# A change to a kernel

A Trainium2 kernel in raw Bass. Each change is traced through the code before it is run; then its result is given, and at the end why.

## The inputs

From the reference program:

~~~python
kernel_name = 'mk_decoder_preln_d1_seqx_r4_d37e57'
~~~

The reference program's inputs, by name, type and shape:

~~~text
x: float32 [4, 1024, 256]
ctx_1024: float32 [4, 77, 256]
L0_attn_time_decay: float32 [64]
L0_attn_time_first: float32 [64]
L0_attn_W_key: float32 [64, 256]
L0_attn_W_value: float32 [64, 256]
L0_attn_W_output: float32 [256, 64]
L0_attn_W_shift: float32 [256, 256]
L0_attn_shift_gate: float32 [256]
L0_attn_ln_w: float32 [256]
L0_attn_ln_b: float32 [256]
L0_xattn_wq: float32 [256, 256]
L0_xattn_bq: float32 [256]
L0_xattn_wk: float32 [256, 256]
L0_xattn_bk: float32 [256]
L0_xattn_wv: float32 [256, 256]
L0_xattn_bv: float32 [256]
L0_xattn_wo: float32 [256, 256]
L0_xattn_bo: float32 [256]
L0_ffn_Wg: float32 [16, 256]
L0_ffn_bg: float32 [16]
L0_ffn_Wgu: float32 [16, 256, 512]
L0_ffn_bgu: float32 [16, 512]
L0_ffn_Wd: float32 [16, 256, 256]
L0_ffn_bd: float32 [16, 256]
~~~

## The kernel

This version passes the check below. Parts that the changes do not touch are left out, as marked.

~~~python
from contextlib import ExitStack
import concourse.bass as bass
from concourse import mybir
ALU = mybir.AluOpType
ACT = mybir.ActivationFunctionType
AX = mybir.AxisListType
F32 = mybir.dt.float32
F16 = mybir.dt.float16
I32 = mybir.dt.int32
U32 = mybir.dt.uint32
ds = bass.ds
P = 128
D = 256
DC = D // P
B, T, KEYS = 4, 1024, 77
NTOK = B * T
TILES = NTOK // P
# ... lines 18 to 23 left out
NCH = -(-GK // P)
LAST = GK - (NCH - 1) * P
GT = 4
GTOK = GT * P
GROUPS = TILES // GT
NEXP, TOPK, E = 16, 2, 256
F = 2 * E
# ... lines 31 to 38 stand in the diff
GUS = XSC * WSC
ONE = 16.0
GDS = 2 * GUS
YS = GDS * WSC
ALPHA, LIMIT = 1.702, 7.0
YCH = 8
YT = TILES // YCH
# ... lines 46 to 63 left out
Q_ALL = Q_CTX + DC * B * KEYS
# ... lines 65 to 68 left out
assert A_PIECES + 2 * PIECES * (NTOK // 512 - 1) == NPIECE
A_ROOTS = 12
assert DC * F == 2 * PW and DC * E == PW
W_DOWN, LOW = 2 * 2 * PW, PW
# ... lines 73 to 79 stand in the diff
        def sb(name, shape, dt):
            return ctx.enter_context(nc.sbuf_tensor(name, shape, dt))
        def sem(name):
            return ctx.enter_context(nc.semaphore(name))
        X = sb("X", [P, TILES, D], F32)
        W16 = sb("W16", [P, NPIECE, 2, PW], F16)
        CST = sb("CST", [P, C_ALL], F32)
        KRAW = sb("KRAW", [P, 2, DC, B, KEYS], F16)
# ... lines 88 to 95 left out
        UP16 = sb("UP16", [P, P], F16)
        ON16 = sb("ON16", [P, P], F16)
        BEX = sb("BEX", [2 * NEXP, F + E], F16)
        TOK = sb("TOK", [P, TILES], I32)
# ... lines 100 to 110 stand in the diff
        def tiles(v):
            return v.rearrange("p (k d) -> p k d", k=16)
        def turned(v):
            return v.rearrange("p (c t) -> p c t", c=DC)
        def halves(v):
            return v.rearrange("p (h c t) -> p h c t", h=2, c=DC)
        TW = ar(8192, GTOK)
        ST = ar(8704, 2 * GTOK).rearrange("p (h t) -> p h t", h=2)
        PB = ar(0, NCH * GTOK).rearrange("p (n t) -> p n t", n=NCH)
        XQ = ar(2560, GT * D).rearrange("p (k d) -> p k d", k=GT)
        XQT = ar(3584, DC * GTOK).rearrange("p (c t) -> p c t", c=DC)
        X3, X3T = XQ, XQT
        QH = ar(4608, DC * GTOK, F16).rearrange("p (b c t) -> p b c t", b=2, c=DC)
# ... lines 124 to 130 stand in the diff
        CU = ar(2052, 2 * E).rearrange("p (b e) -> p b e", b=2)
        CGD = ar(2564, 2 * E).rearrange("p (b e) -> p b e", b=2)
        GH = ar(3076, E, F16).rearrange("p (b c t) -> p b c t", b=2, c=DC)
        GL = ar(3332, E, F16).rearrange("p (b c t) -> p b c t", b=2, c=DC)
        CY = ar(3588, 2 * D).rearrange("p (b e) -> p b e", b=2)
        PAD = ar(7400, ROW)
        OHT = ar(4614, P, F16)[:, 0:P]
        TAB = ar(4742, 2 * P, I32)
        PAIR = ar(5472, 2 * P)
        QUAD = ar(5728, P // 2, I32)
# ... lines 141 to 154 stand in the diff
        VSB = spare(6, 1)[0:KEYS, 0:B * D].rearrange("p (b e) -> p b e", b=B)
        KTMP = spare(6, 1)[:, B * D:B * D + B * KEYS]
        BRAW = spare(7, 1)
        SCR = spare(7, 1)[:, F + E:]
        w2 = w_words[:, 8 * WEX // 2:8 * WEX // 2 + 2 * 16 * D]
        stat = w_words[:, 13 * WEX // 2 + B * D:14 * WEX // 2]
        STAT = stat[:, 0:192].rearrange("p (b k w) -> p b k w", b=2, k=16)
        MVA = stat[:, 192:256].rearrange("p (b k w) -> p b k w", b=2, k=16)
        XN = [tiles(ar(0, 16 * D)), tiles(w2[:, 0:16 * D])]
        XNT = [turned(ar(4096, 16 * D)), turned(w2[:, 16 * D:])]
        XST = [halves(ar(4096, 16 * D)), halves(w2[:, 16 * D:])]
        RS = sb("RS", [P, 2, 2, 16], F32)
        MVQ = sb("MVQ", [P, TILES, 2], F32)
        RSQ = sb("RSQ", [P, 2, TILES], F32)
# ... lines 169 to 173 left out
        MT = sb("MT", [2 * HEADS, GTOK], F16)
        LG = sb("LG", [P, GT, NEXP], F32)
        M8 = sb("M8", [P, GT, 8], F32)
        I8 = sb("I8", [P, GT, 8], U32)
# ... lines 178 to 184 stand in the diff
        def bank(i, n=1):
            return ctx.enter_context(nc.psum_tensor(f"bank{i}", [P, n * 512], F32))
        SC = [bank(0), bank(1)]
        MXP = bank(2, 2)
        NUM, DEN = bank(4), bank(5)
        WA, WB = bank(6), bank(7)
        WK = [WA, WB]
        MXB = MXP[:, :].rearrange("p (b n) -> p b n", b=2)
        TRA, SHA, KVA, OUA = [SC[0], SC[1]], [MXB[:, 0], MXB[:, 1]], [NUM, DEN], [WA, WB]
        LGP, UPP, ONP = MXB[:, 0, 320:384], MXB[:, 0, 384:448], MXB[:, 1, 384:448]
        MTP = [MXB[0:2 * HEADS, h, 320:448].bitcast(F16) for h in range(2)]
        XTP = [SC[0][:, 0:D].bitcast(F16), SC[1][:, 0:D].bitcast(F16)]
        GUP, GTP, YP = [MXB[:, 0], MXB[:, 1]], [NUM, DEN], [WA, WB]
        def cst_w(c0, n, c):
# ... lines 199 to 205 stand in the diff
        names += """a_stat a_aggr a_rs a_nrm a_turn a_ev a_sh a_xg a_xs a_stat2 a_aggr2 a_rs2 a_kv a_tanh a_exp
            a_wkv a_scan a_out a_x1 stq vaq rsq_r root_s""".split()
        names += """xq_r t_mm xqT_r q_mm qh_r ql_r mx_mm mx_r mh_s mh_r mt_mm mT_r sc_mm exp_r pv_mm rec_s at_r
            xb_r out_mm x2_r""".split()
# ... lines 210 to 224 stand in the diff
        ORDER = HALF_TILES[0] + HALF_TILES[1]
        x_t = x.rearrange("(i p) d -> p i d", p=P)
        out_t = out.rearrange("(i p) d -> p i d", p=P)
        def pads(eng, half):
            for e in range(half * NEXP // 2, (half + 1) * NEXP // 2):
                r = eng.value_load(RUNI[0:1, e:e + 1], min_val=0, max_val=XS_ROWS - P)
                eng.dma_start(xs_rows[ds(r, P), :], PAD).then_inc(s[f"pads{half}"], 16)
        @block.sync
        def _(sp):
            def xload(q):
                sp.dma_start(X[:, 8 * q:8 * q + 8, :], x_t[:, 8 * q:8 * q + 8, :]).then_inc(XIN[q], 16)
            xload(0)
            sp.dma_start(CST[:, :], cst).then_inc(s["cst_in"], 16)
# ... lines 238 to 240 left out
            sp.dma_start(KVC[:, 0:Q_ALL], kvc).then_inc(s["kvc_in"], 16)
            sp.dma_start(BRAW[0:2 * NEXP, 0:F + E], bexp).then_inc(s["bex_in"], 16)
            def wload(e, q, h):
                if not (isinstance(h, int) and h == 0):
                    sp.wait_ge(WIN[q], 16 * h)
                sp.dma_start(w_words[:, ds(e * (PIECES * PW), PIECES * PW)].rearrange("p (n w) -> p n w", w=PW),
                             wexp[ds(e * PIECES, PIECES)].rearrange("n p w -> p n w")).then_inc(WIN[q], 16)
# ... lines 248 to 250 left out
            sp.wait_ge(s["v_sb"], B)
            for b in range(B):
                for m in range(DC):
                    sp.dma_start(v_flat[b, m].rearrange("(h k) e -> k h e", k=KEYS),
                                 VSB[:, b, m * P:(m + 1) * P].rearrange("p (h e) -> p h e", h=HG))\
                        .then_inc(s["v_out"], 16)
            sp.wait_ge(s["v_out"], 16 * B * DC)
            def vload(b, first=False):
# ... lines 259 to 265 stand in the diff
            vload(0, True)
            sp.wait_ge(s["a_kv"], 4)
            sp.wait_ge(s["vaq"], 2)
            sp.wait_ge(s["ind_ready"], 1)
            sp.wait_ge(s["bex_ready"], 1)
# ... lines 271 to 280 stand in the diff
            sp.wait_ge(s["pads1"], 16 * (NEXP // 2))
            for q in range(2):
                sp.wait_ge(SCT[q], 16 * TOPK * TILES // 2)
            sp.wait_ge(s["c_cp"], 2)
            def load(n, q, first=False):
# ... lines 286 to 292 stand in the diff
            load(2, 0)
# ... lines 294 to 310 stand in the diff
            n1 = [0]
            def c1(ins):
                n1[0] += 1
                ins.then_inc(s["consts1"], 1)
            def sel(v, op, base, pattern, cm, fill=0.0):
                pool.wait_ge(s["consts1"], n1[0])
                c1(pool.affine_select(out=v, in_=v, compare_op=op, fill=fill, base=base, pattern=pattern,
                                      channel_multiplier=cm))
            c1(pool.memset(HALF[:, :], -0.5))
            c1(pool.memset(ID32[:, :], 0.0))
            sel(ID32[:, :], ALU.not_equal, 0, [[-1, P]], 1, 1.0)
            pool.wait_ge(s["consts1"], n1[0])
            c1(pool.tensor_copy(ID16[:, :], ID32[:, :]))
            assert n1[0] == 4
            def root(mv, rs, k, scale=1.0, alone=False):
                n = rs.shape[2]
                def step(i, ins):
                    ins.then_inc(s["root_s"], 1)
                    w = pool.wait_ge(s["root_s"], k * 3 + i)
                    if alone:
                        w.then_inc(s["pool_past"], 1)
                step(1, pool.tensor_scalar(rs[:, 0], mv[:, :, 1], EPS, 1.0 / (scale * scale), ALU.add, ALU.mult))
                step(2, pool.tensor_tensor(rs[:, 0], rs[:, 0], HALF[:, 0:n], ALU.pow))
                step(3, pool.tensor_tensor(rs[:, 1], rs[:, 0], mv[:, :, 0], ALU.mult))
                return pool.tensor_scalar(rs[:, 1], rs[:, 1], -1.0, 0.0, ALU.mult, ALU.add)
            c1(pool.memset(MK[:, :], 1.0))
            sel(MK[:, :], ALU.is_ge, 0, [[-HD, HG]], 1)
            sel(MK[:, :], ALU.is_ge, HD - 1, [[HD, HG]], -1)
            c1(pool.memset(MV[:, :, :, :, :].rearrange("p a b c d -> p (a b c d)"), 1.0))
# ... lines 340 to 342 left out
                sel(MV[:, :, v], ALU.is_ge, (KEYS - 1) - 2 * KEYS * v, [[-a, n] for a, n in pat], -1)
            c1(pool.memset(ON16[:, :], 1.0))
            c1(pool.memset(UP16[:, :], 1.0))
# ... lines 346 to 352 stand in the diff
            pool.wait_ge(s["consts1"], n1[0])
            c1(pool.tensor_scalar(ECAP[:, :], IOTA[:, :], float(CAP), 0.0, ALU.mult, ALU.add))
            pool.wait_ge(s["consts1"], n1[0])
# ... lines 356 to 374 left out
            def split(n, q):
                pool.wait_ge(s["w_hi"], n + 1).then_inc(s["pool_past"], 1)
                w = W16[:, ds(n, 1), :, :].rearrange("p a v w -> p (a v) w")
                pool.tensor_tensor(w[:, 1], STG[:, q], w[:, 0], ALU.subtract).then_inc(s["w_split"], 1)
            roots_2(1)
            def kcur(b, bp):
                if not (isinstance(b, int) and b < 2):
                    pool.wait_ge(s["sc_mm"], (b - 1) * (4 * NCH))
                for m in range(DC):
                    for v in range(2):
                        ins = pool.tensor_tensor(
                            KCUR[:, ds(bp, 1), m, v].rearrange("p a h k -> p (a h) k"),
                            KRAW[:, v, m, ds(b, 1), :].broadcast_to([P, HG, KEYS]),
# ... lines 388 to 395 left out
            pool.tensor_tensor(IND[:, :], IND[:, :], ind2, ALU.add).then_inc(s["ind_ready"], 1)
# ... lines 397 to 403 left out
            def add_bo(g):
                pool.wait_ge(s["xq_r"], 4 * g + 4)
                for j in range(GT):
                    xt = X[:, ds(g * GT + j, 1), :].rearrange("p a d -> p (a d)")
                    ins = pool.tensor_tensor(xt, xt, CST[:, C_BO:C_BO + D], ALU.add)
                ins.then_inc(s["xb_r"], 1)
            def root3(g):
                pool.wait_ge(s["va3"], g + 1).then_inc(s["pool_past"], 1)
                root(MVA3, RS3, g + A_ROOTS, XSC, True).then_inc(s["rs3_r"], 1)
            def low_rows(g, par):
                pool.wait_ge(s["hi_r"], g + 1)
                for j in range(GT):
                    hl = RB[:, par, j, 0:D].bitcast(F16).rearrange("p (v d) -> p v d", v=2)
                    ins = pool.tensor_tensor(hl[:, 1], X3[:, j, :], hl[:, 0], ALU.subtract)
                ins.then_inc(s["lo_r"], 1)
            def scatter(g, par):
                pool.wait_ge(s["lo_r"], g + 1).then_inc(s["pool_past"], 1)
                pool.wait_ge(s["slot_r"], g + 1).then_inc(s["pool_past"], 1)
                for j in range(GT):
                    for k in range(TOPK):
                        pool.indirect_dma_start(
                            xs_rows, bass.IndirectOffsetOnAxis(ap=SLOT[:, par, k, j:j + 1], axis=0),
                            RB[:, par, j, :], None, bounds_check=XS_ROWS - 1, oob_is_err=True)\
                            .then_inc(SCT[par], 16)
            def body(g, b, par, out=True, log=True, attn=True, nxt=True, nextk=None):
                if attn:
                    add_bo(g)
                if attn and nxt:
                    for k in range(PIECES):
                        split(g * (2 * PIECES) + (A_PIECES + k), k % 2)
                if out:
                    root3(g - 1)
                if log:
                    scatter(g - 2, par)
                if attn and nxt:
                    for k in range(PIECES, 2 * PIECES):
                        split(g * (2 * PIECES) + (A_PIECES + k), k % 2)
                if out:
                    low_rows(g - 1, 1 - par)
# ... lines 443 to 446 left out
            with pool.Fori(1, B - 1) as b:
                body(b * 2, b, 0, nextk=(b + 1) % 2)
                body(b * 2 + 1, b, 1)
            body(GROUPS - 2, B - 1, 0)
            body(GROUPS - 1, B - 1, 1, nxt=False)
# ... lines 452 to 494 stand in the diff
            act.activation(CST[:, C_GATE:C_GATE + D], CST[:, C_GATE:C_GATE + D], ACT.Tanh, scale=0.5)\
                .then_inc(s["gate_tanh"], 1)
            act.activation(SMALL[:, 0:1], CST[:, C_TD:C_TD + 1], ACT.Exp).then_inc(s["etf_exp"], 1)
            act.activation(SMALL[:, 1:2], CST[:, C_TF:C_TF + 1], ACT.Exp).then_inc(s["etf_exp"], 1)
            def whi(n, q, e_sem, loaded):
                act.wait_ge(e_sem, loaded).then_inc(s["act_past"], 1)
                if not (isinstance(n, int) and n < 2):
                    act.wait_ge(s["w_split"], n - 1).then_inc(s["act_past"], 1)
                act.activation(STG[:, q], w_words[:, ds(n * PW, PW)], ACT.Copy, scale=WSC).then_inc(s["w_scaled"], 1)
                act.wait_ge(s["w_scaled"], n + 1).then_inc(s["act_past"], 1)
                act.activation(W16[:, ds(n, 1), 0, :].rearrange("p a w -> p (a w)"), STG[:, q], ACT.Copy)\
                    .then_inc(s["w_hi"], 1)
            def norm_a(p, k, stage, n):
                src = X[:, 16 * p + k, :] if stage == 0 else XN[p][:, k, :]
                act.activation(XN[p][:, k, :], src, ACT.Identity, scale=RS[:, p, 0, n:n + 1],
                               bias=RS[:, p, 1, n:n + 1]).then_inc(s["a_nrm"], 1)
            def evac_a(u, dst):
                act.wait_ge(s["a_turn"], u + 1)
                act.activation(dst, TRA[u % 2][:, 0:D].rearrange("p (c t) -> p c t", c=DC), ACT.Copy)\
# ... lines 514 to 533 left out
            def wkv_exp(w):
# ... lines 535 to 537 left out
                act.activation(TW, KVA[0][:, :], ACT.Tanh, scale=0.5, bias=SMALL[:, 5:6]).then_inc(s["a_tanh"], 1)
                act.wait_ge(s["a_tanh"], w + 1)
                act.activation(TW, TW, ACT.Exp, scale=SMALL[:, 4:5], bias=SMALL[:, 4:5]).then_inc(s["a_exp"], 1)
            stage_1(0)
            stage_1(1)
            for m in range(DC):
                act.wait_ge(s["k_mm"], m + 1)
                act.wait_ge(s["small_ready"], 1)
                act.activation(KRAW[:, 0, m].rearrange("p b k -> p (b k)"), WK[m][:, 0:B * KEYS], ACT.Identity,
                               scale=0.25, bias=SMALL[:, 2 + m:3 + m]).then_inc(s["k_hi"], 1)
# ... lines 548 to 558 left out
            def norm_q(g, j, first=False):
# ... lines 560 to 565 left out
                act.activation(XQ[:, j, :], X[:, ds(g * GT + j, 1), :].rearrange("p a d -> p (a d)"), ACT.Identity,
                               scale=RSQ[:, 0, ds(g * GT + j, 1)], bias=RSQ[:, 1, ds(g * GT + j, 1)])\
                    .then_inc(s["xq_r"], 1)
            def evac_t(g):
                for r in range(2):
                    act.wait_ge(s["t_mm"], 2 * g + r + 1)
                    act.activation(XQT[:, :, 2 * r * P:2 * (r + 1) * P],
                                   WK[r][:, :].rearrange("p (j c t) -> p c j t", j=2, c=DC),
                                   ACT.Copy).then_inc(s["xqT_r"], 1)
# ... lines 575 to 597 left out
            def rows_hi(g, par, k):
                if not (isinstance(k, int) and k == 0):
                    act.wait_ge(SCT[par], k * (16 * TOPK * GT)).then_inc(s["act_past"], 1)
# ... lines 601 to 604 left out
            def evac_t3(g):
                for r in range(2):
                    act.wait_ge(s["t3_mm"], 2 * g + r + 1)
                    act.activation(X3T[:, :, 2 * r * P:2 * (r + 1) * P],
                                   WK[r][:, :].rearrange("p (j c t) -> p c j t", j=2, c=DC),
                                   ACT.Copy).then_inc(s["x3T_r"], 1)
            def pair_exp(g):
                act.wait_ge(s["rd_s"], g + 1)
                act.activation(RD[:, 1, :], RD[:, 0, :], ACT.Exp).then_inc(s["rd_e"], 1)
            def body(g, b, par, out=True, log=True, attn=True, nxt=True):
                first = isinstance(g, int) and g == 0
# ... lines 616 to 630 left out
                if out:
                    norm_3(g - 1)
                    rows_hi(g - 1, 1 - par, b - 1 + par)
                if nxt:
                    evac_q(g + 1, 1 - par)
# ... lines 636 to 655 left out
            with act.Fori(1, B - 1) as b:
                body(b * 2, b, 0)
                body(b * 2 + 1, b, 1)
            body(GROUPS - 2, B - 1, 0)
            body(GROUPS - 1, B - 1, 1, nxt=False)
            body(GROUPS, B, 0, attn=False, nxt=False)
            pair_exp(GROUPS - 1)
            def c_tanh(n, q):
                act.wait_ge(s["cg_r"], n + 1)
                act.activation(CT[:, q], CG[:, q], ACT.Tanh, scale=ALPHA / 2).then_inc(s["ctanh_r"], 1)
            def c_gh(n, q):
# ... lines 667 to 677 stand in the diff
            c_tanh(0, 0)
            c_tanh(1, 1)
            c_gh(0, 0)
            c_tanh(2, 0)
            c_gh(1, 1)
            c_y(0, 0, 0, True)
            c_tanh(3, 1)
            c_gh(2, 0)
            c_y(1, 1, 0, True)
            with act.Fori(0, (NSLOT - 5) // 2) as t:
                c_tanh(t * 2 + 4, 0)
                c_gh(t * 2 + 3, 1)
                c_y(t * 2 + 2, 0, t + 1)
                c_tanh(t * 2 + 5, 1)
                c_gh(t * 2 + 4, 0)
                c_y(t * 2 + 3, 1, t + 1)
            c_tanh(NSLOT - 1, 0)
            c_gh(NSLOT - 2, 1)
            c_y(NSLOT - 3, 0, (NSLOT - 3) // 2)
            c_gh(NSLOT - 1, 0)
            c_y(NSLOT - 2, 1, (NSLOT - 3) // 2)
            c_y(NSLOT - 1, 0, (NSLOT - 1) // 2)
        @block.tensor
        def _(pe):
# ... lines 702 to 784 left out
            pe.wait_ge(s["v_sb"], B)
# ... lines 786 to 803 left out
            def s1_turn(g):
                if isinstance(g, int) and g == 1:
                    pe.wait_ge(s["ql_r"], 2)
                elif not (isinstance(g, int) and g == 0):
                    pe.wait_ge(s["x2_r"], 2 * (g - 1))
# ... lines 809 to 833 left out
            def s2_scores(g, par, bp, m, c, units=iter(())):
# ... lines 835 to 850 left out
                pe.matmul(o, kh, QH[:, par, m], start=False, stop=True).then_inc(s["sc_mm"], 1)
# ... lines 852 to 943 left out
            pe.wait_ge(s["run_s"], 5 * (GROUPS - 1))
# ... lines 945 to 947 left out
            pe.wait_ge(s["run_s"], 5 * GROUPS)
# ... lines 949 to 956 left out
            def c_turn(n, q, t):
                pe.wait_ge(RINS[q], 16 * (t + 1))
# ... lines 959 to 983 left out
            def c_tg(n, q):
                pe.wait_ge(s["cgd_r"], n + 1)
                if not isinstance(n, int) or n >= 2:
                    pe.wait_ge(s["cgl_r"], n - 1)
                for c in range(DC):
                    mm = pe.transpose(GTP[q][:, c * P:(c + 1) * P], CGD[:, q, c * P:(c + 1) * P], ID32[:, :])
                mm.then_inc(s["ctg_mm"], 1)
            def c_down(n, q, e):
                if not isinstance(n, int) or n >= 2:
                    pe.wait_ge(s["cy_r"], n - 1)
                pe.wait_ge(s["cgl_r"], n + 1)
# ... lines 995 to 1001 left out
                mm.then_inc(s["cd_mm"], 1)
# ... lines 1003 to 1036 left out
        def _(dve):
# ... lines 1038 to 1061 left out
            def biases():
# ... lines 1063 to 1065 left out
                dve.tensor_scalar(br[:, F:F + E], br[:, F:F + E], YS / ONE, None, ALU.mult).then_inc(s["bex_s"], 1)
# ... lines 1067 to 1069 left out
                dve.tensor_tensor(br, br, BEX[:, :], ALU.subtract).then_inc(s["bex_s"], 1)
# ... lines 1071 to 1077 left out
                dve.scalar_tensor_tensor(out=BEX[:, :], in0=BEX[:, :], scalar=mhi, in1=br, op0=ALU.mult,
                                         op1=ALU.add).then_inc(s["bex_ready"], 1)
            def vcur(b):
                dve.wait_ge(s["v_in"], (b + 1) * (32 * DC))
                for m in range(DC):
                    for n in range(2):
                        rows, c0, c1 = (P, 0, NCH - 1) if n == 0 else (LAST, NCH - 1, NCH)
                        vf = VFLAT[0:rows, m, c0:c1, :]
                        nn = c1 - c0
                        ins = dve.tensor_tensor(
# ... lines 1088 to 1120 left out
            def recur(p, h):
                w = 2 * p + h
                dve.wait_ge(s["a_exp"], w + 1)
                dve.scalar_tensor_tensor(out=TW, in0=KVA[1][:, :], scalar=SMALL[:, 6:7], in1=TW,
                                         op0=ALU.add, op1=ALU.mult).then_inc(s["a_wkv"], 1)
# ... lines 1126 to 1133 left out
            def add_1(p, h):
                for r in range(4):
# ... lines 1136 to 1139 left out
                    dve.tensor_tensor(xt, xt, OUA[r % 2][:, :], ALU.add).then_inc(s["a_x1"], 1)
# ... lines 1141 to 1161 left out
            dve.tensor_scalar(gate, gate, -0.5, 0.5, ALU.mult, ALU.add).then_inc(s["wsh_done"], 1)
# ... lines 1163 to 1180 left out
            def s1_ql(g, par):
                for m in range(DC):
                    dve.wait_ge(s["qh_r"], 2 * g + m + 1)
                    dve.scalar_tensor_tensor(out=QL[:, par, m], in0=WK[m][:, :], scalar=CST[:, C_BQ + m:C_BQ + m + 1],
                                             in1=QH[:, par, m], op0=ALU.add, op1=ALU.subtract).then_inc(s["ql_r"], 1)
            def s1_max(g):
                for u in range(16):
                    j, m, half = u // 4, u // 2 % 2, u % 2
                    dve.wait_ge(s["mx_mm"], 16 * g + (u + 1))
                    dve.tensor_reduce(MX[:, j, m * HG + 4 * half:m * HG + 4 * half + 4],
                                      MXB[:, half, 0:GK // 2].rearrange("p (h k) -> p h k", k=KEYS),
                                      AX.X, ALU.max).then_inc(s["mx_r"], 1)
# ... lines 1193 to 1199 left out
            def s2_attn(g, m):
                dve.wait_ge(s["pv_mm"], 2 * g + (m + 1))
                dve.reciprocal(AT[:, m], DEN[:, :]).then_inc(s["rec_s"], 1)
                dve.wait_ge(s["rec_s"], 2 * g + (m + 1))
                dve.tensor_tensor(AT[:, m], AT[:, m], NUM[:, :], ALU.mult).then_inc(s["at_r"], 1)
            def s2_x2(g):
                for r in range(2):
# ... lines 1207 to 1209 left out
                    xt = X[:, ds(g * GT + 2 * r, 2), :].rearrange("p a d -> p (a d)")
                    dve.tensor_tensor(xt, xt, WK[r][:, :], ALU.add).then_inc(s["x2_r"], 1)
            def s3_stats(g):
                dve.wait_ge(s["x2_r"], 2 * g + 2).then_inc(s["dve_past"], 1)
                for j in range(GT):
                    ins = dve.bn_stats(STAT3[:, j, :], X[:, ds(g * GT + j, 1), :].rearrange("p a d -> p (a d)"))
                ins.then_inc(s["st3"], 1)
                dve.wait_ge(s["st3"], g + 1).then_inc(s["dve_past"], 1)
                if not (isinstance(g, int) and g == 0):
# ... lines 1219 to 1222 left out
            def s3_logits(g, par, k):
                dve.wait_ge(s["lg_mm"], g + 1)
                dve.scalar_tensor_tensor(
                    out=LG[:, :, :], in0=LGP.rearrange("p (j e) -> p j e", j=GT), scalar=1.0 / XSC,
                    in1=CST[:, C_BG:C_BG + NEXP].unsqueeze(1).broadcast_to([P, GT, NEXP]),
                    op0=ALU.mult, op1=ALU.add).then_inc(s["lg_r"], 1)
# ... lines 1229 to 1233 left out
                dve.tensor_tensor(RD[:, 0, :], M8[:, :, 1], M8[:, :, 0], ALU.subtract).then_inc(s["rd_s"], 1)
# ... lines 1235 to 1238 left out
                dve.tensor_copy(IF[:, :, :], I8[:, :, 0:TOPK]).then_inc(s["if_r"], 1)
                dve.wait_ge(s["if_r"], g + 1)
                for q in range(TOPK):
                    ins = dve.tensor_tensor(MS[:, q], IOTA[:, :].unsqueeze(1).broadcast_to([P, GT, NEXP]),
                                            IF[:, :, q:q + 1].broadcast_to([P, GT, NEXP]), ALU.is_equal)
                ins.then_inc(s["ms_s"], 1)
                dve.wait_ge(s["ms_s"], g + 1)
# ... lines 1246 to 1260 stand in the diff
                        .then_inc(s["run_s"], 1)
                    dve.wait_ge(s["run_s"], 5 * g + (j + 1))
                dve.tensor_tensor(LG[:, :, :], RUN[:, 0:GT, :], UPP.rearrange("p (j e) -> p j e", j=GT),
                                  ALU.add).then_inc(s["run_s"], 1)
                dve.wait_ge(s["run_s"], 5 * g + 5)
                dve.tensor_copy(RUN[:, 0, :], RUN[:, GT, :]).then_inc(s["pos_s"], 1)
                for q in range(TOPK):
                    ins = dve.tensor_tensor(MS[:, q], MS[:, q], LG[:, :, :], ALU.mult)
                ins.then_inc(s["sl_s"], 1)
                dve.wait_ge(s["sl_s"], g + 1)
                dve.tensor_reduce(SLF[:, :, :], MS[:, :, :, :], AX.X, ALU.add).then_inc(s["slf_s"], 1)
                dve.wait_ge(s["slf_s"], g + 1)
                dve.tensor_copy(SLOT[:, par], SLF[:, :, :]).then_inc(s["slot_r"], 1)
            def body(g, b, par, b1=None, out=True, log=True, attn=True, nxt=True):
                if log:
                    s3_logits(g - 2, par, b - 1)
# ... lines 1277 to 1279 left out
                if log:
                    s3_slots(g - 2, par)
                if attn:
                    s2_attn(g, 0)
                if nxt:
                    s1_ql(g + 1, 1 - par)
# ... lines 1286 to 1298 left out
            with dve.Fori(1, B - 1) as b:
# ... lines 1300 to 1306 left out
            dve.wait_ge(s["lo_r"], GROUPS)
            dve.wait_ge(s["pos_s"], GROUPS)
# ... lines 1309 to 1330 left out
            link(dve.tensor_scalar(j_in, j_in, float(P), None, ALU.mult))
            row = CW[:, 0, 1:2]
            link(dve.scalar_tensor_tensor(out=row, in0=ei, scalar=float(CAP), in1=j_in, op0=ALU.mult, op1=ALU.add))
            link(dve.tensor_scalar(row, row, float(NEXP * CAP), None, ALU.min))
            link(dve.tensor_scalar(CW[:, 0, 0:1], ei, float(NEXP - 1), None, ALU.min))
            link(dve.tensor_scalar(DIAG, ID16[:, :], CW[:, 0, 0:1], None, ALU.mult))
            for v in range(2):
                link(dve.tensor_scalar(CW[:, 8 + v], IOTA[:, :], CW[:, 0, 0:1], ONE, ALU.is_equal, ALU.mult))
            dve.wait_ge(s["c_mm"], 3)
            dve.tensor_copy(EXB, NUM[:, 0:P]).then_inc(s["eb_r"], 1)
# ... lines 1341 to 1344 left out
            dve.scalar_tensor_tensor(out=PAIR[0:1, P:P + P // 2], in0=odd[:, :, 1], scalar=float(NEXP),
                                     in1=odd[:, :, 0], op0=ALU.mult, op1=ALU.add)
            dve.scalar_tensor_tensor(out=PAIR[0:1, P + P // 2:2 * P - 1], in0=odd[:, 1:, 0], scalar=float(NEXP),
                                     in1=odd[:, 0:P // 2 - 1, 1], op0=ALU.mult, op1=ALU.add)\
                .then_inc(s["quad_s"], 1)
            dve.wait_ge(s["quad_s"], 2)
            dve.scalar_tensor_tensor(out=QUAD[0:1, 0:P // 2 - 2], in0=PAIR[0:1, P + P // 2 + 1:2 * P - 1],
                                     scalar=float(NEXP ** 2), in1=PAIR[0:1, P:P + P // 2 - 2],
                                     op0=ALU.mult, op1=ALU.add).then_inc(s["c_cp"], 1)
# ... lines 1354 to 1364 left out
            def c_glu(n, q):
                dve.wait_ge(s["ctanh_r"], n + 1)
                dve.scalar_tensor_tensor(out=CT[:, q], in0=CT[:, q], scalar=1.0, in1=CG[:, q],
                                         op0=ALU.add, op1=ALU.mult).then_inc(s["ct1_r"], 1)
                dve.wait_ge(s["ct1_r"], n + 1)
# ... lines 1370 to 1393 stand in the diff
            c_gate(NSLOT - 1, 0)
# ... lines 1395 to 1409 stand in the diff
    from concourse.bass_utils import run_bass_kernel_spmd
    a = {k: np.asarray(v) for k, v in inputs.items()}
    def chunks(w):
# ... lines 1413 to 1428 left out
    ctx_t = a["ctx_1024"].reshape(B * KEYS, D).T
# ... lines 1430 to 1439 left out
    arrays = {"x": a["x"].reshape(NTOK, D), "cst": cst, "kvc": kvc, "wexp": wexp, "bexp": bexp}
    arrays = {f"in_{n}": np.ascontiguousarray(v) for n, v in arrays.items()}
    nc = bacc.Bacc("TRN2", target_bir_lowering=False, num_devices=1)
    args = [nc.dram_tensor(n, v.shape, mybir.dt.from_np(v.dtype), kind="ExternalInput").ap()
            for n, v in arrays.items()]
    args.append(nc.dram_tensor("out_0", (NTOK, D), F32, kind="ExternalOutput").ap())
    build_decoder(nc, *args)
    r = run_bass_kernel_spmd(nc, [arrays], core_ids=[0])
    return np.asarray(r.results[0]["out_0"]).reshape(B, T, D)
~~~

## The check

Each version is built for the chip and then run in the instruction-level simulator with its race detector on. The run must end, and the outputs must be finite and agree with the reference within bounds. A version can fail by a data race, a semaphore race, a deadlock, NaN or inf, wrong values, a read of memory that it has not written, or a refusal by the build. The simulator fills memory that was never written with NaN and refuses most reads of bytes that still belong to an earlier tile.

## Change 1, to the kernel above

~~~diff
--- before.py
+++ after.py
@@ -31,8 +31,7 @@
 CAP = NTOK + P
 NSLOT = (TOPK * NTOK + NEXP * (P - 1)) // P
 XS_ROWS = NEXP * CAP + P
-ROW = D + 2
-FAR = 1 << 20
+ROW = D + 4
 EPS = 1e-5
 XSC = 16.0
 WSC = 16.0
@@ -73,7 +72,7 @@
 WEX = 2 * PIECES * PW
 def build_decoder(nc, x, cst, kvc, wexp, bexp, out):
     xs_rows = nc.dram_tensor("xs_rows", (XS_ROWS, ROW), F32, kind="Internal").ap()
-    y_rows = nc.dram_tensor("y_rows", (TOPK * NTOK, D), F32, kind="Internal").ap()
+    sums = nc.dram_tensor("sums", (NTOK + P, D), F32, kind="Internal").ap()
     v_flat = nc.dram_tensor("v_flat", (B, HEADS // HG, GK, HD), F32, kind="Internal").ap()
     ctx = ExitStack()
     with ctx:
@@ -100,11 +99,11 @@
         IOTA = sb("IOTA", [P, NEXP], F32)
         RUN = sb("RUN", [P, GT + 1, NEXP], F32)
         ECAP = sb("ECAP", [P, NEXP], F32)
-        RW = sb("RW", [P, TOPK, TILES], F32)
+        RW = sb("RW", [P, GT], F32)
         HALF = sb("HALF", [P, TPB], F32)
         SMALL = sb("SMALL", [P, 16], F32)
         STG = sb("STG", [P, 2, PW], F32)
-        AR = sb("AR", [P, 9744], F32)
+        AR = sb("AR", [P, 9760], F32)
         def ar(at, n, dt=F32):
             v = AR[:, at:at + n]
             return v if dt == F32 else v.bitcast(dt)
@@ -124,7 +123,7 @@
         QL = ar(5632, DC * GTOK, F16).rearrange("p (b c t) -> p b c t", b=2, c=DC)
         AT = ar(6656, DC * GTOK).rearrange("p (c t) -> p c t", c=DC)
         RB = ar(7680, 2 * GT * ROW).rearrange("p (b k w) -> p b k w", b=2, k=GT)
-        RIN = ar(0, 2 * ROW).rearrange("p (b w) -> p b w", b=2)
+        RIN = ar(7680, 2 * ROW).rearrange("p (b w) -> p b w", b=2)
         XTS = ar(516, 2 * D, F16).rearrange("p (b v t) -> p b v t", b=2, v=4)
         CG = ar(1028, 2 * E).rearrange("p (b e) -> p b e", b=2)
         CT = ar(1540, 2 * E).rearrange("p (b e) -> p b e", b=2)
@@ -141,14 +140,12 @@
         RUNI = ar(4998, NEXP, I32)
         CW = ar(5014, 10 * NEXP).rearrange("p (a e) -> p a e", e=NEXP)
         CWI = ar(5014 + 10 * NEXP, NEXP, I32)
-        NIX = ar(5190, 2, I32)
-        IXF = ar(5192, 2)
-        CIX = ar(5194, NSLOT)
+        NIX = ar(5190, 4, I32)
+        WY = ar(0, 2 * NSLOT).rearrange("p (a n) -> p a n", a=2)
         DIAG = ar(5273, P // 2, F16)
         EXB = ar(5337, P)
         w_flat = W16[:, :, :, :].rearrange("p n v w -> p (n v w)")
         w_words = w_flat.bitcast(F32)
-        Y01 = w_words[:, 0:TOPK * TILES * D].rearrange("p (k i d) -> p k i d", k=TOPK, i=TILES)
         def spare(e, n):
             return w_words[:, e * WEX // 2:(e + n) * WEX // 2]
         KVC = spare(NEXP - 2, 2)
@@ -178,7 +175,6 @@
         IF = sb("IF", [P, GT, TOPK], F32)
         MS = sb("MS", [P, TOPK, GT, NEXP], F32)
         MS16 = sb("MS16", [P, GT, NEXP], F16)
-        TOKF = sb("TOKF", [P, TILES], F32)
         SLF = sb("SLF", [P, TOPK, GT], F32)
         SLOT = sb("SLOT", [P, 2, TOPK, GT], I32)
         RD = sb("RD", [P, 3, GT], F32)
@@ -199,7 +195,7 @@
             return CST[:, c0 + c * n:c0 + (c + 1) * n]
         names = []
         names += """cst_in kvc_in bex_in xin0 xin1 xin2 xin3 w_in0 w_in1 v_out v_in sct0 sct1 pads0 pads1 rin0 rin1
-            ysc0 ysc1 y_in0 y_in1 y_in2 y_in3 y_in4 y_in5 y_in6 y_in7 out_done""".split()
+            ysum x2_out out_done""".split()
         names += """consts1 consts_ready ind_ready small_ready gate_tanh etf_exp wsh_ready wsh_done wkv_ready
             kv_bias_ready k_mm k_hi k_tmp k_ready kcur_r v_mm v_sb vcur_r bex_s bex_ready w_scaled w_hi
             w_split""".split()
@@ -210,15 +206,13 @@
         names += """st3 va3 rs3_r xn3_r hi_r lo_r t3_mm x3T_r lg_mm lg_r top_r ix_r if_r ms_s ms_r px_mm rd_s rd_e
             rd_r run_s pos_s sl_s slf_s slot_r""".split()
         names += """c_tab c_tabe c_mm quad_s c_cp eb_r pad_r ct_mm cxt_r cgu_mm cg_r cu_r ctanh_r ct1_r cgd_r
-            ctg_mm cgh_r cgl_r cd_mm cy_r ixa ixb cix_r nix_r f_s f_r""".split()
+            ctg_mm cgh_r cgl_r cd_mm cy_r wy_s wy_r nix_r""".split()
         names += """act_past pool_past dve_past""".split()
         s = {n: sem(n) for n in names}
         SCT = [s["sct0"], s["sct1"]]
         RINS = [s["rin0"], s["rin1"]]
-        YSC = [s["ysc0"], s["ysc1"]]
         XIN = [s[f"xin{i}"] for i in range(4)]
         WIN = [s["w_in0"], s["w_in1"]]
-        YIN = [s[f"y_in{i}"] for i in range(YCH)]
         block = ctx.enter_context(nc.Block())
         HALF_TILES = [[bb * TPB + SHIFT_TILES * h + j for bb in range(2) for j in range(SHIFT_TILES)]
                       for h in range(2)]
@@ -259,7 +253,7 @@
                 if not first:
                     sp.wait_ge(s["vcur_r"], b)
                 for m in range(DC):
-                    v = v_flat[ds(b, 1), m].rearrange("a n e -> (a n) e")
+                    v = v_flat[b, m]
                     sp.dma_start(VFLAT[:, m, 0:NCH - 1, :],
                                  v[0:(NCH - 1) * P, :].rearrange("(n p) e -> p n e", p=P)).then_inc(s["v_in"], 16)
                     sp.dma_start(VFLAT[0:LAST, m, NCH - 1, :], v[(NCH - 1) * P:GK, :]).then_inc(s["v_in"], 16)
@@ -271,10 +265,21 @@
             with sp.Fori(3, NEXP // 2) as h:
                 wload(h * 2, 0, h)
                 wload(h * 2 + 1, 1, h)
-            with sp.Fori(1, B) as b:
-                vload(b)
+            sums_t = sums[0:NTOK, :].rearrange("(i p) d -> p i d", p=P)
+            def x2_out(g):
+                sp.wait_ge(s["x2_r"], 2 * g + 2)
+                sp.dma_start(sums_t[:, GT * g:GT * (g + 1), :], X[:, GT * g:GT * (g + 1), :]).then_inc(s["x2_out"], 16)
+            vload(1)
+            x2_out(0)
+            vload(2)
+            x2_out(1)
+            x2_out(2)
+            vload(3)
+            for g in range(3, GROUPS):
+                x2_out(g)
             sp.wait_ge(s["c_tab"], 1)
             sp.wait_ge(s["pad_r"], 2)
+            sp.dma_start(sums[NTOK:NTOK + P, :], PAD[:, 0:D]).then_inc(s["x2_out"], 16)
             pads(sp, 0)
             sp.dma_start(xs_rows[NEXP * CAP:XS_ROWS, :], PAD).then_inc(s["pads0"], 16)
             sp.wait_ge(s["pads0"], 16 * (NEXP // 2 + 1))
@@ -286,7 +291,8 @@
                 r = sp.value_load(TAB[0:1, ds(P + n, 1)], min_val=0, max_val=XS_ROWS - P)
                 if not first:
                     sp.wait_ge(s["ct_mm"], n - 1)
-                    sp.wait_ge(s["cix_r"], n - 1)
+                    sp.wait_ge(s["nix_r"], n - 1)
+                    sp.wait_ge(s["wy_r"], n - 1)
                 sp.dma_start(RIN[:, q, :], xs_rows[ds(r, P), :]).then_inc(RINS[q], 16)
             load(0, 0, True)
             load(1, 1, True)
@@ -294,17 +300,11 @@
             with sp.Fori(0, (NSLOT - 3) // 2) as t:
                 load(t * 2 + 3, 1)
                 load(t * 2 + 4, 0)
-            for q in range(2):
-                sp.wait_ge(YSC[q], 16 * ((NSLOT + 1 - q) // 2))
-            y_t = y_rows.rearrange("(k i p) d -> p k i d", k=TOPK, p=P)
+            sp.wait_ge(s["ysum"], 16 * NSLOT)
+            sums_c = sums[0:NTOK, :].rearrange("(c p i) d -> c p (i d)", c=YCH, p=P)
+            out_c = out.rearrange("(c p i) d -> c p (i d)", c=YCH, p=P)
             for c in range(YCH):
-                for k in range(TOPK):
-                    sp.dma_start(Y01[:, k, YT * c:YT * (c + 1), :], y_t[:, k, YT * c:YT * (c + 1), :])\
-                        .then_inc(YIN[c], 16)
-            for c in range(YCH):
-                sp.wait_ge(s["f_r"], YT * (c + 1))
-                sp.dma_start(out_t[:, YT * c:YT * (c + 1), :], X[:, YT * c:YT * (c + 1), :])\
-                    .then_inc(s["out_done"], 16)
+                sp.dma_start(out_c[c], sums_c[c]).then_inc(s["out_done"], 16)
             sp.wait_ge(s["out_done"], 16 * YCH)
         @block.gpsimd
         def _(pool):
@@ -346,7 +346,6 @@
             sel(UP16[:, :], ALU.is_gt, 0, [[1, P]], -1)
             c1(pool.iota(TOK[:, :], [[P, TILES]], base=0, channel_multiplier=1))
             pool.wait_ge(s["consts1"], n1[0])
-            c1(pool.tensor_scalar(TOKF[:, :], TOK[:, :], 1.0, float(NTOK), ALU.mult, ALU.add))
             c1(pool.iota(SCR[:, 700:700 + NEXP].bitcast(I32), [[1, NEXP]], base=0, channel_multiplier=0))
             pool.wait_ge(s["consts1"], n1[0])
             c1(pool.tensor_copy(IOTA[:, :], SCR[:, 700:700 + NEXP].bitcast(I32)))
@@ -452,43 +451,34 @@
             body(GROUPS, B, 0, attn=False)
             pool.memset(PAD, 0.0).then_inc(s["pad_r"], 1)
             pool.wait_ge(s["pad_r"], 1)
-            pool.memset(PAD[:, D:D + 1], float(FAR)).then_inc(s["pad_r"], 1)
+            pool.tensor_scalar(PAD[:, D:D + 1].bitcast(I32), TOK[:, 0:1], 1.0, float(NTOK), ALU.mult, ALU.add)\
+                .then_inc(s["pad_r"], 1)
             scatter(GROUPS - 1, 1)
             pool.wait_ge(s["eb_r"], 1)
-            def y_index(n, q, t):
-                pool.wait_ge(RINS[q], 16 * (t + 1)).then_inc(s["pool_past"], 1)
-                pool.tensor_tensor(IXF[:, q:q + 1], RIN[:, q, D + 1:ROW], EXB[:, ds(n, 1)], ALU.subtract)\
-                    .then_inc(s["ixa"], 1)
-                pool.wait_ge(s["ixa"], n + 1).then_inc(s["pool_past"], 1)
-                pool.tensor_scalar(IXF[:, q:q + 1], IXF[:, q:q + 1], 0.0, float(NTOK), ALU.is_equal, ALU.mult)\
-                    .then_inc(s["ixb"], 1)
-                pool.wait_ge(s["ixb"], n + 1).then_inc(s["pool_past"], 1)
-                pool.tensor_tensor(CIX[:, ds(n, 1)], RIN[:, q, D:D + 1], IXF[:, q:q + 1], ALU.subtract)\
-                    .then_inc(s["cix_r"], 1)
-            def y_scatter(n, q, t, first=False):
-                if not first:
-                    pool.wait_ge(YSC[q], 16 * t).then_inc(s["pool_past"], 1)
-                pool.wait_ge(s["cix_r"], n + 1).then_inc(s["pool_past"], 1)
-                pool.tensor_copy(NIX[:, q:q + 1], CIX[:, ds(n, 1)]).then_inc(s["nix_r"], 1)
+            def y_index(n, k, t):
+                pool.wait_ge(RINS[k % 2], 16 * (t + 1)).then_inc(s["pool_past"], 1)
+                if not (isinstance(n, int) and n < 4):
+                    pool.wait_ge(s["ysum"], 16 * (n - 3)).then_inc(s["pool_past"], 1)
+                pool.tensor_copy(NIX[:, k:k + 1], RIN[:, k % 2, D:D + 1].bitcast(I32)).then_inc(s["nix_r"], 1)
+            def y_add(n, k):
+                pool.wait_ge(s["nix_r"], n + 1).then_inc(s["pool_past"], 1)
                 pool.wait_ge(s["cy_r"], n + 1).then_inc(s["pool_past"], 1)
-                pool.wait_ge(s["nix_r"], n + 1).then_inc(s["pool_past"], 1)
+                if not (isinstance(n, int) and n == 0):
+                    pool.wait_ge(s["ysum"], 16 * n).then_inc(s["pool_past"], 1)
                 pool.indirect_dma_start(
-                    y_rows, bass.IndirectOffsetOnAxis(ap=NIX[:, q:q + 1], axis=0), CY[:, q, :], None,
-                    bounds_check=TOPK * NTOK - 1, oob_is_err=False).then_inc(YSC[q], 16)
-            y_index(0, 0, 0)
-            y_index(1, 1, 0)
-            y_index(2, 0, 1)
-            y_index(3, 1, 1)
-            y_scatter(0, 0, 0, True)
-            y_index(4, 0, 2)
-            y_scatter(1, 1, 0, True)
-            with pool.Fori(1, (NSLOT - 3) // 2) as t:
-                y_index(t * 2 + 3, 1, t + 1)
-                y_scatter(t * 2, 0, t)
-                y_index(t * 2 + 4, 0, t + 2)
-                y_scatter(t * 2 + 1, 1, t)
+                    sums, bass.IndirectOffsetOnAxis(ap=NIX[:, k:k + 1], axis=0), CY[:, k % 2, :], None,
+                    bounds_check=NTOK + P - 1, oob_is_err=True, compute_op=ALU.add).then_inc(s["ysum"], 16)
+            for n in range(3):
+                y_index(n, n, n // 2)
+            for n in range(4):
+                y_index(n + 3, (n + 3) % 4, (n + 3) // 2)
+                y_add(n, n)
+            with pool.Fori(1, (NSLOT - 3) // 4) as t:
+                for k in range(4):
+                    y_index(t * 4 + (k + 3), (k + 3) % 4, t * 2 + (k + 3) // 2)
+                    y_add(t * 4 + k, k)
             for n in range(NSLOT - 3, NSLOT):
-                y_scatter(n, n % 2, n // 2)
+                y_add(n, n % 4)
         @block.scalar
         def _(act):
             act.wait_ge(s["cst_in"], 16)
@@ -667,11 +657,12 @@
                 act.wait_ge(s["ctg_mm"], n + 1)
                 act.activation(GH[:, q].rearrange("p c t -> p (c t)"), GTP[q][:, 0:E], ACT.Copy)\
                     .then_inc(s["cgh_r"], 1)
-            def c_y(n, q, t, first=False):
+            def c_y(n, q, t=0, first=False):
                 act.wait_ge(s["cd_mm"], n + 1)
+                act.wait_ge(s["wy_r"], n + 1)
                 if not first:
-                    act.wait_ge(YSC[q], 16 * t)
-                act.activation(CY[:, q], YP[q][:, 0:D], ACT.Copy, scale=1.0 / YS).then_inc(s["cy_r"], 1)
+                    act.wait_ge(s["ysum"], 16 * (n - 1))
+                act.activation(CY[:, q], YP[q][:, 0:D], ACT.Copy, scale=WY[:, 1, ds(n, 1)]).then_inc(s["cy_r"], 1)
             act.wait_ge(s["c_tab"], 1)
             act.wait_ge(s["pad_r"], 2)
             pads(act, 1)
@@ -1246,15 +1237,17 @@
                 dve.tensor_tensor(MS16[:, :, :], MS[:, 0], MS[:, 1], ALU.add).then_inc(s["ms_r"], 1)
                 if not (isinstance(k, int) and k == 0):
                     dve.wait_ge(SCT[par], k * (16 * TOPK * GT))
-                dve.tensor_copy(RB[:, par, :, D], TOKF[:, ds(g * GT, GT)])
+                dve.tensor_copy(RB[:, par, :, D].bitcast(I32), TOK[:, ds(g * GT, GT)])
                 dve.tensor_copy(RB[:, par, :, D + 1], IF[:, :, 0])
             def s3_slots(g, par):
                 dve.wait_ge(s["rd_e"], g + 1)
                 dve.tensor_scalar(RD[:, 2, :], RD[:, 1, :], 1.0, None, ALU.add).then_inc(s["rd_r"], 1)
-                dve.wait_ge(s["rd_r"], 2 * g + 1)
-                dve.reciprocal(RW[:, 0, ds(g * GT, GT)], RD[:, 2, :]).then_inc(s["rd_r"], 1)
-                dve.wait_ge(s["rd_r"], 2 * g + 2)
-                dve.tensor_tensor(RW[:, 1, ds(g * GT, GT)], RD[:, 1, :], RW[:, 0, ds(g * GT, GT)], ALU.mult)
+                dve.wait_ge(s["rd_r"], 3 * g + 1)
+                dve.reciprocal(RW[:, :], RD[:, 2, :]).then_inc(s["rd_r"], 1)
+                dve.wait_ge(s["rd_r"], 3 * g + 2)
+                dve.tensor_tensor(RB[:, par, :, D + 2], RD[:, 1, :], RW[:, :], ALU.mult).then_inc(s["rd_r"], 1)
+                dve.wait_ge(s["rd_r"], 3 * g + 3)
+                dve.tensor_tensor(RB[:, par, :, D + 3], RW[:, :], RB[:, par, :, D + 2], ALU.subtract)
                 dve.wait_ge(s["px_mm"], g + 1)
                 for j in range(GT):
                     dve.tensor_tensor(RUN[:, j + 1, :], RUN[:, j, :], ONP[:, j * NEXP:(j + 1) * NEXP], ALU.add)\
@@ -1370,24 +1363,38 @@
                 dve.wait_ge(s["cu_r"], n + 1)
                 dve.scalar_tensor_tensor(out=CGD[:, q], in0=CU[:, q], scalar=GUS, in1=CT[:, q],
                                          op0=ALU.add, op1=ALU.mult).then_inc(s["cgd_r"], 1)
+            def c_weight(n, q, t):
+                dve.wait_ge(RINS[q], 16 * (t + 1))
+                dve.scalar_tensor_tensor(out=WY[:, 0, ds(n, 1)], in0=RIN[:, q, D + 1:D + 2], scalar=EXB[:, ds(n, 1)],
+                                         in1=RIN[:, q, D + 3:D + 4], op0=ALU.is_equal, op1=ALU.mult)\
+                    .then_inc(s["wy_s"], 1)
+                dve.wait_ge(s["wy_s"], n + 1)
+                dve.tensor_scalar(WY[:, 1, ds(n, 1)], WY[:, 0, ds(n, 1)], RIN[:, q, D + 2:D + 3], 1.0 / YS,
+                                  ALU.add, ALU.mult).then_inc(s["wy_r"], 1)
             def c_gl(n, q):
                 dve.wait_ge(s["cgh_r"], n + 1)
                 dve.tensor_tensor(GL[:, q].rearrange("p c t -> p (c t)"), GTP[q][:, 0:E],
                                   GH[:, q].rearrange("p c t -> p (c t)"), ALU.subtract).then_inc(s["cgl_r"], 1)
+            dve.wait_ge(s["eb_r"], 1)
             c_xt(0, 0)
+            c_weight(0, 0, 0)
             c_xt(1, 1)
+            c_weight(1, 1, 0)
             c_gate(0, 0)
             c_glu(0, 0)
             c_xt(2, 0)
+            c_weight(2, 0, 1)
             c_gate(1, 1)
             c_gl(0, 0)
             c_glu(1, 1)
             with dve.Fori(0, (NSLOT - 3) // 2) as t:
                 c_xt(t * 2 + 3, 1)
+                c_weight(t * 2 + 3, 1, t + 1)
                 c_gate(t * 2 + 2, 0)
                 c_gl(t * 2 + 1, 1)
                 c_glu(t * 2 + 2, 0)
                 c_xt(t * 2 + 4, 0)
+                c_weight(t * 2 + 4, 0, t + 2)
                 c_gate(t * 2 + 3, 1)
                 c_gl(t * 2 + 2, 0)
                 c_glu(t * 2 + 3, 1)
@@ -1395,15 +1402,6 @@
             c_gl(NSLOT - 2, 1)
             c_glu(NSLOT - 1, 0)
             c_gl(NSLOT - 1, 0)
-            for c in range(YCH):
-                dve.wait_ge(YIN[c], 32)
-                for i in range(YT * c, YT * (c + 1)):
-                    dve.scalar_tensor_tensor(out=X[:, i, :], in0=Y01[:, 0, i, :], scalar=RW[:, 0, i:i + 1],
-                                             in1=X[:, i, :], op0=ALU.mult, op1=ALU.add).then_inc(s["f_s"], 1)
-                for i in range(YT * c, YT * (c + 1)):
-                    dve.wait_ge(s["f_s"], i + 1)
-                    dve.scalar_tensor_tensor(out=X[:, i, :], in0=Y01[:, 1, i, :], scalar=RW[:, 1, i:i + 1],
-                                             in1=X[:, i, :], op0=ALU.mult, op1=ALU.add).then_inc(s["f_r"], 1)
 def kernel(**inputs):
     import numpy as np
     import concourse.bacc as bacc
~~~

### Trace

1. Hunks in order.
 - `ROW` goes 258 → 260; `FAR` goes.
 - DRAM `y_rows` becomes `sums` (4224 rows).
 - `RW` becomes [P, GT]; `AR` grows to 9760.
 - `RIN` moves to 7680, `WY` sits at 0, `NIX` has 4 columns, and `IXF`, `CIX`, `Y01`, `TOKF` go.
 - Semaphores: `ysum`, `x2_out`, `wy_s`, `wy_r` arrive; `ysc*`, `y_in*`, `ixa`, `ixb`, `cix_r`, `f_s`, `f_r` go.
 - SP: vloads unrolled with `x2_out(g)` between them, a pad write to `sums`, new `load` waits, DRAM to DRAM output.
 - Pool: integer pad index, `y_index`, `y_add` with accumulate.
 - ACT: `c_y` scales by `WY`.
 - DVE: token and weights into `RB`, `c_weight`, final combine removed.

2. Constants: NTOK 4096, TILES 32, GROUPS 8. NSLOT = (8192+2032)//128 = 79, so NSLOT-3 = 76, with 19 trips by four and 38 by two.

3. Arena. `RB` spans 7680 to 7680+2*4*260 = 9760, exactly `AR`. `PAD` spans 7400..7660, below `RB`. `NIX` takes 5190..5194, after `CWI` (5174..5190) and before `DIAG` (5273). `WY` takes 0..158, where `RIN` was, below `XTS` at 516. `AR` adds 64 bytes per partition while `RW` and `TOKF` give back more.

4. Does `RIN` (7680..8200) overwrite rows still being scattered? Each parity has 4 groups × 8 DMAs × 16 = 512. SP waits `SCT[q]` for 16*2*32//2 = 512 before any `load`. Those scatters themselves waited for `lo_r` and `slot_r`. Closed.

5. Row contents. D holds an int token, D+1 the first expert, D+2 w2, and D+3 w1-w2. `rd_r` rises three times per group and the waits are 3g+1, 3g+2, 3g+3. The D+3 write carries no increment, but `slot_r` comes from a later DVE instruction behind several waits. Reuse of the buffer is behind `dve.wait_ge(SCT[par], k * 128)` in `s3_logits`, which precedes `s3_slots`.

6. Weight. `(D+1 == EXB) * (w1-w2)`, then add w2, then multiply by 1/YS, gives w1/YS for the first expert and w2/YS for the second. Pads hold zeros, so the result is 0. `EXB` is written by DVE and waited for through `eb_r`. Both `WY` operations are separated by `wy_s`. The added ScalarE scale is a [P,1] pointer operand, which the Trainium skill allows.

7. Indices. Pad row p carries NTOK+p, 4096..4223, in bounds for 4224 rows. A slot mixes distinct tokens of one expert with distinct pad rows, so no index repeats within one DMA. That matters because the Trainium skill's DMA page says a repeated accumulate destination keeps only one addend. `memset` is separated from the index write by `pad_r` 1; SP and ACT wait for 2. Accumulation is issued from Pool, the required path.

8. Accumulates against each other. Add n waits `ysum >= 16*n`, so only one is in flight and partial increments are unambiguous. First trips: add 0 has no wait, add 1 waits 16. Middle: t=10, k=2 gives n=42, waits 672. Last: n=78 waits 1248, and SP then waits 1264. Tokens reaching two experts are serialized.

9. `NIX` and `CY` reuse. `y_index(4)` waits 16 and overwrites column 0, used by add 0. `y_index(78)` waits 1200, covering add 74. `c_y(2)` waits 16, `c_y(78)` waits 1232, covering add 76 on the same `CY` half. The range(4) prologue indexes 3..6; the Fori covers adds 4..75 and indexes 7..78; the tail is 76..78.

10. Deadlock? `load(3)` needs `ct_mm`, `nix_r`, `wy_r` at 2; `y_index(1)` and `c_weight(1)` precede any dependence on slot 3. `load(4)` needs 3, given by `y_index(2)` and `c_weight(2)`. `y_index(4)` needs add 0, issued just before it. `c_weight(3)` follows only `c_xt(3)` and earlier slots. No cycle. SP's `vload(2)` follows `x2_out(0)` and `vload(3)` follows `x2_out(2)`; these batches serve groups 4 and 6, so by that numbering earlier groups can finish. The exact `vcur` calls are left out.

11. `X` for `x2_out(g)`: the wait `x2_r >= 2g+2` covers both halves of four tiles. With the final combine removed, no printed line writes those tiles afterwards. `sums_t` maps token = i*128+p, matching `TOK`. The output view regroups both sides identically.

12. Who orders the base values in `sums` before the accumulates? The writers are `sp.dma_start(sums_t[...], X[...]).then_inc(s["x2_out"], 16)`, eight times, plus the write of rows NTOK..NTOK+127: total 144. Readers and writers of the same rows include Pool's `indirect_dma_start(sums, ..., compute_op=ALU.add)`. `y_add` waits for `nix_r`, `cy_r` and `ysum`. No printed wait names `x2_out`, and the unchanged left-out lines predate that name.

13. Could another chain close it? SP later waits `pads0 >= 144`, then `pads1`, `SCT`, `c_cp`, and issues `load`. `RINS` leads to `nix_r` and then to the add. This orders the *issue* of the base writes before the adds, and completion of the pads, not completion of the base writes. The DMA page of the Trainium skill says completion is not FIFO per issuing engine, and that the author's ordering is the completion semaphore. `x2_r` shows only that the source was ready.

14. A counterargument: the same page says a semaphore write on an SDMA engine lands after every earlier write from that engine. The pads after the base writes span 128 partitions, so they may use all 16 engines and in practice land after them. That is a property of the engine split, not a wait on the writing DMA. Whether the detector credits it the Trainium skill does not say. The accumulate's read and write of `sums` remain unordered by any semaphore of the base DMA, and SP's closing `ysum` wait does not cover it either.

15. Weighing. Layout, weights, index uniqueness, slot counts and queue order all close. The one open access is the `x2_out` writes to DRAM `sums` against the first accumulates. Numbers would probably be right in a run, since the base writes start much earlier. A detector needing a semaphore edge should report the pair first. Forecast: a data race on `sums`, with a real chance of passing if queue order is credited.

Verdict before the run: it fails with a data race (chance of passing: 30 in 100).

### Result

The version passed the check. It also gave the right result on a Trainium2 chip.

## Why change 1 passed

A near version deadlocked:

~~~text
DeadlockException: Deadlock detected!
simulate(): machine quiescent with 8 timeline(s) still parked — deadlock:
  Core 0: PE waits for SP, SP waits for PL, PL waits for ACT, ACT waits for DVE, DVE waits for PE.
  The program has branches, so an instruction said to be still to come may never run.
  Core 0: PE is stuck at I-4803 (EventSemaphore, just before kernel.py:945): rin1 (Sem116) is 16 and must be >= 32. SP I-356 (DMACopy, kernel.py:296) would add 16, but comes 2 instructions after I-351, where SP is stuck.
[cut]
~~~

From that version to this one (the hunks that bear on the fault; 4 others are left out):

~~~diff
--- before.py
+++ after.py
@@ -141,6 +141,6 @@
         CW = ar(5014, 10 * NEXP).rearrange("p (a e) -> p a e", e=NEXP)
         CWI = ar(5014 + 10 * NEXP, NEXP, I32)
-        NIX = ar(5190, 2, I32)
-        WY = ar(5192, 4).rearrange("p (a q) -> p a q", a=2)
+        NIX = ar(5190, 4, I32)
+        WY = ar(0, 2 * NSLOT).rearrange("p (a n) -> p a n", a=2)
         DIAG = ar(5273, P // 2, F16)
         EXB = ar(5337, P)
@@ -456,19 +456,28 @@
             scatter(GROUPS - 1, 1)
             pool.wait_ge(s["eb_r"], 1)
-            pool.wait_ge(s["x2_out"], 16 * (GROUPS + 1))
-            def y_add(n, q, t):
-                pool.wait_ge(RINS[q], 16 * (t + 1)).then_inc(s["pool_past"], 1)
-                pool.tensor_copy(NIX[:, q:q + 1], RIN[:, q, D:D + 1].bitcast(I32)).then_inc(s["nix_r"], 1)
+            def y_index(n, k, t):
+                pool.wait_ge(RINS[k % 2], 16 * (t + 1)).then_inc(s["pool_past"], 1)
+                if not (isinstance(n, int) and n < 4):
+                    pool.wait_ge(s["ysum"], 16 * (n - 3)).then_inc(s["pool_past"], 1)
+                pool.tensor_copy(NIX[:, k:k + 1], RIN[:, k % 2, D:D + 1].bitcast(I32)).then_inc(s["nix_r"], 1)
+            def y_add(n, k):
+                pool.wait_ge(s["nix_r"], n + 1).then_inc(s["pool_past"], 1)
                 pool.wait_ge(s["cy_r"], n + 1).then_inc(s["pool_past"], 1)
-                pool.wait_ge(s["nix_r"], n + 1).then_inc(s["pool_past"], 1)
                 if not (isinstance(n, int) and n == 0):
                     pool.wait_ge(s["ysum"], 16 * n).then_inc(s["pool_past"], 1)
                 pool.indirect_dma_start(
-                    sums, bass.IndirectOffsetOnAxis(ap=NIX[:, q:q + 1], axis=0), CY[:, q, :], None,
+                    sums, bass.IndirectOffsetOnAxis(ap=NIX[:, k:k + 1], axis=0), CY[:, k % 2, :], None,
                     bounds_check=NTOK + P - 1, oob_is_err=True, compute_op=ALU.add).then_inc(s["ysum"], 16)
-            y_add(0, 0, 0)
-            with pool.Fori(0, (NSLOT - 1) // 2) as t:
-                y_add(t * 2 + 1, 1, t)
-                y_add(t * 2 + 2, 0, t + 1)
+            for n in range(3):
+                y_index(n, n, n // 2)
+            for n in range(4):
+                y_index(n + 3, (n + 3) % 4, (n + 3) // 2)
+                y_add(n, n)
+            with pool.Fori(1, (NSLOT - 3) // 4) as t:
+                for k in range(4):
+                    y_index(t * 4 + (k + 3), (k + 3) % 4, t * 2 + (k + 3) // 2)
+                    y_add(t * 4 + k, k)
+            for n in range(NSLOT - 3, NSLOT):
+                y_add(n, n % 4)
         @block.scalar
         def _(act):
~~~

The easiest place to break is the gate on `load(3, 1)`: SP waits for `nix_r` >= 2 before it refills `RIN`. Pool now issues `for n in range(3): y_index(n, n, n // 2)` before any `y_add`, so that count needs no `cy_r`. `NIX` has four columns to hold the early indices.

In the near version the copy for slot 1 stood inside `y_add(1, 1, 0)`, behind `y_add(0, 0, 0)` and its `cy_r` >= 1. ACT issues `c_y(0, 0, 0, True)` only after `c_tanh(2, 0)`. That needs DVE's `c_gate(2)`, which follows `c_xt(3)`, which likely waits for PE's transpose of slot 3, which needs `rin1` >= 32. The message prints this ring: PE, SP, PL, ACT, DVE, with `rin1` at 16.

The other risk is the base of `sums`. The near version's Pool waited for `x2_out` >= 144 before its first add; this version drops that wait, and no printed wait here names `x2_out`. SP issues its pads after those writes and waits `pads0` >= 144, all nine DMAs in full. Each spans 128 rows, so k = 16. The Trainium skill's DMA page states the deciding rule: the semaphore increment lands only after every earlier write from that SDMA engine, across queues. `load`, `RINS` and `nix_r` carry the order to Pool. How the detector credits this is not printed.

The trace in hindsight. Steps 13 and 15 went wrong. Step 13 said the chain ordered "the *issue* of the base writes before the adds, and completion of the pads, not completion of the base writes". It applied the rule that completion is not FIFO without checking k. That warning concerns a later DMA on few engines after one on more. Here `eng.dma_start(xs_rows[ds(r, P), :], PAD)` has 128 rows, so it posts from all 16 engines, behind the base writes issued earlier.

Step 14 quoted the strong-ordering rule, then softened a computable k to "may use all 16 engines" and set the order aside as "a property of the engine split, not a wait on the writing DMA". `sp.wait_ge(s["pads0"], 16 * (NEXP // 2 + 1))` closes the case.

Step 2 miscounted: `pool.Fori(1, (NSLOT - 3) // 4)` makes 18 trips, not 19; step 9's coverage of adds 4 to 75 is right. Step 10 reached the right line, but never followed `c_y(0)` behind `c_tanh(2, 0)`, where the near version hangs.

To carry over. When a DMA's own semaphore is never waited on, compute k for a later DMA of the same issuing engine whose full count is awaited: if it posts from every engine the earlier one used, its strongly ordered increments cover those writes. When a buffer refill waits on a consumer, check that the consumer is issued ahead of work that needs the refill.
